# Cross-attention block with residual, then a layer-normalised gated-Gelu feed-forward with residual

A Trainium2 kernel in raw Bass, and a series of changes to it. Each change is traced through the code, then its result is given.

Each of the 8 passes handles two batches: a loop of 20 `SLOTS` runs attention for pass `p` beside the down-projection of pass `p - 1` and the projections of pass `p + 1`, and a loop of 8 `UNITS` then runs the gated up-projection beside the next pass's `scores`. PE issues the matmuls and transposes into eight PSUM banks named `A`, `T`, `O` and `G`. ACT takes the high parts, exponentials and Gelu; the vector engine takes low parts, maxima, norms and products; Pool takes the remainders, inverse roots and weight clamps. SP loads weight chunks into reused places such as `st0` and `st1` once the earlier chunk there has been converted. Every bank, slot and chunk is handed over by counting semaphores that grow across passes.

## The inputs

The reference program's inputs, by name, type and shape:

~~~text
x: float32 [16, 128, 512]
ctx_2048: float32 [16, 128, 512]
L0_xattn_Wq: float32 [512, 512]
L0_xattn_Wk: float32 [128, 512]
L0_xattn_Wv: float32 [128, 512]
L0_xattn_Wfc: float32 [512, 512]
L0_xattn_bfc: float32 [512]
L0_ffn_w_gating: float32 [2, 512, 2048]
L0_ffn_w_linear: float32 [2048, 512]
~~~

## The kernel

This version passes the check below. Parts that the changes do not touch are left out, as marked.

~~~python
from contextlib import ExitStack
import concourse.bass as bass
from concourse import mybir
F32 = mybir.dt.float32
F32R = mybir.dt.float32r
F16 = mybir.dt.float16
BF16 = mybir.dt.bfloat16
FP8 = mybir.dt.float8e4
ALU = mybir.AluOpType
ACT = mybir.ActivationFunctionType
AX_X = mybir.AxisListType.X
AX_XY = mybir.AxisListType.XY
P = 128
D = 512
KT = D // P
BATCHES = 16
SEQ = 128
NB = 2
TOK = NB * SEQ
NP = BATCHES // NB
RING = 3
HEADS, GROUPS, HD = 32, 8, 16
HPG = HEADS // GROUPS
PAIRS = GROUPS // 2
HIDDEN = 2048
HT = HIDDEN // P
EPS = 1e-5
FP8_MAX = 240.0
QUARTER = HD ** -0.5
TILES = NB * GROUPS
LAG = 3
PBUF = LAG + 1
P32BUF = 3
VPARTS = 3
VW = VPARTS * HD + 1
UHEADS = 2 * HPG
USES = HEADS // UHEADS
SUMS = NB * USES
CHUNK = 1024
MAX_ROWS = 2
SROWS = 96
UH = 4
UPB = HT // UH
UNITS = NB * UPB
W_KV, W_Q, W_FC, W_GATE, W_LIN = 0, 1, 3, 5, 5 + HT
CHUNKS = W_LIN + HT // 2
W_EARLY, W_CAST_SLOTS = 4, 4
W_CLAMPED = [c for c in range(W_GATE, CHUNKS) if c < W_GATE + 8 or c > W_LIN]
W_LATE = len(W_CLAMPED) - W_EARLY - W_CAST_SLOTS
W_LATE_SPLIT = -4
W_DVE = [c for c in range(W_GATE, CHUNKS) if c not in W_CLAMPED]
W_PLACE = (["st0", "st1", "q0", "q1", "q2", "q3", "x", "p", "st0", "st1", "q0", "q1", "q2"]
           + ["q3", "x", "st0", "st1", "q0", "q1", "q2", "q3"]
           + ["x", "st0", "st1", "st0", "st1", "st0", "st1", "st0"])
W_FIRST_LOADS = 8
SLOTS = TILES + LAG + 1
S_SCORES = {True: {0: 2, 1: 2, 2: 2, 3: 2}, False: {}}
S_MAX = {True: 5, False: 0}
S_K = {True: 5, False: 1}
S_V = {True: (6, 7), False: (2, 3)}
S_X = {True: (8, 9), False: (4, 5)}
S_Q = {True: (10, 11, 12, 13), False: (6, 7, 8, 9)}
S_NORM = {True: 4, False: 0}
TURN_OUT, PROJECT_OUT, RESIDUAL, TURN_X2 = 11, (12, 13), 14, 17
DOWN = [(0, 1, 3), (0, 3, 5), (0, 5, 7), (0, 7, 9), (0, 9, 11), (0, 11, 13), (0, 13, 15), (0, 15, 16)]
FINISH = (9, 17)
CHUNK_SLOT = dict(enumerate(W_DVE))
# ... lines 68 to 80 left out
A_AT, A_SEQ = bank_sequence()
def xattn_ffn_kernel(nc, x_d, ctx_d, w_d, bfc_d, out_d):
    ctx = ExitStack()
    with ctx:
        def sb(name, shape, dt):
            return ctx.enter_context(nc.sbuf_tensor(name, shape, dt))
        def sem(name):
            return ctx.enter_context(nc.semaphore(name))
# ... lines 89 to 108 left out
        with nc.sbuf_tensor("raw", [P, 2, PAIRS, CHUNK], F32) as raw:
# ... lines 110 to 125 left out
        x2T = sb("x2T", [P, NB, KT, P], FP8)
        gate = sb("gate", [P, 2, UH * SEQ], BF16)
        ff = sb("ff", [P, 2, UH * SEQ], BF16)
        prod = sb("prod", [P, 2, UH * SEQ], BF16)
# ... lines 130 to 138 left out
        bank = [ctx.enter_context(nc.psum_tensor(f"bank{i}", [P, D], F32)) for i in range(8)]
        A, T, O, G = bank[0:2], bank[2:4], bank[4:6], bank[6:8]
        up_bank = [(G[0], G[1]), (O[0], O[1])]
        out_bank = [(G[0], G[0], G[0]), (T[0], T[1], T[0])]
        x_in = [[sem(f"x_in{r}{i}") for i in range(NB)] for r in range(RING)]
        c_in = sem("c_in")
        w_in = {name: sem(f"w_in_{name}") for name in dict.fromkeys(W_PLACE)}
        b_in = sem("b_in")
        k_stacked = sem("k_stacked")
        q_stacked = [sem(f"q_stacked{h}") for h in range(PAIRS)]
        m_stacked = [sem(f"m_stacked{i}") for i in range(NB)]
        stored = [sem(f"stored{i}") for i in range(NB)]
        parity_ok, filled, consts, sel_in, ident8_ok = (
            sem("parity_ok"), sem("filled"), sem("consts"), sem("sel_in"), sem("ident8_ok"))
        w_hi, w_lo, w_clamp, w_cast, w_conv = sem("w_hi"), sem("w_lo"), sem("w_clamp"), sem("w_cast"), sem("w_conv")
        c_hi, c_lo = sem("c_hi"), sem("c_lo")
        stat1, mv1_ok, var1_ok, rstd1_ok, xn_ok = (
            sem("stat1"), sem("mv1_ok"), sem("var1_ok"), sem("rstd1_ok"), sem("xn_ok"))
        xT_done, xT_hi, xT_lo = sem("xT_done"), sem("xT_hi"), sem("xT_lo")
        k_done, k_hi, k_lo = sem("k_done"), sem("k_hi"), sem("k_lo")
        v_done, v_half, v_sum, v_hi, v_rest, v_mid, v_ok = (
            sem("v_done"), sem("v_half"), sem("v_sum"), sem("v_hi"), sem("v_rest"), sem("v_mid"), sem("v_ok"))
        q_done, q_hi, q_lo = sem("q_done"), sem("q_hi"), sem("q_lo")
        xb_ok = sem("xb_ok")
        s_done, max_ok, mT_done, mrow_ok = sem("s_done"), sem("max_ok"), sem("mT_done"), sem("mrow_ok")
        st_done, p32_ok, phi_ok, plo_ok = sem("st_done"), sem("p32_ok"), sem("phi_ok"), sem("plo_ok")
        pv_done, orec_ok, osum_ok, ao_ok = sem("pv_done"), sem("orec_ok"), sem("osum_ok"), sem("ao_ok")
        aoT_done, aoT_hi, aoT_lo, fc_done = sem("aoT_done"), sem("aoT_hi"), sem("aoT_lo"), sem("fc_done")
        x1_ok, stat2, mv2_ok, var2_ok, rstd2_ok, xn2_ok, x2T_done, x2T_ok = (
            sem("x1_ok"), sem("stat2"), sem("mv2_ok"), sem("var2_ok"), sem("rstd2_ok"), sem("xn2_ok"),
            sem("x2T_done"), sem("x2T_ok"))
        gate_done, ff_done, ff_ok, gelu_ok, prod_ok, act_ok = (
            sem("gate_done"), sem("ff_done"), sem("ff_ok"), sem("gelu_ok"), sem("prod_ok"), sem("act_ok"))
        lin_done, out_ok = sem("lin_done"), sem("out_ok")
        def tok(i):
            return slice(i * SEQ, (i + 1) * SEQ)
        def chunk_place(c):
            name = W_PLACE[c]
            if name[0] == "s":
                return stage[:, int(name[2]), :]
            if name[0] == "q":
                return raw[:, 1, int(name[1]), :]
            if name == "x":
                return xr[:, 2, :, :].rearrange("p b n -> p (b n)")
            return p32[:, 0:2, :].rearrange("p b n -> p (b n)")
        def chunk_fp8(c):
            if c < W_LIN:
                return wgate8[:, c - W_GATE, :, :, :].rearrange("p k a n -> p (k a n)")
            h = 2 * (c - W_LIN)
            return wlin8[:, h:h + 2, :].rearrange("p h n -> p (h n)")
        def chunk_in(c):
            return w_in[W_PLACE[c]], 16 * W_PLACE[:c + 1].count(W_PLACE[c])
        def chunk_free(c):
            if c < W_GATE:
                return w_lo, c + 1
            return (w_cast, W_CLAMPED.index(c) + 1) if c in W_CLAMPED else (w_conv, W_DVE.index(c) + 1)
        def bank_free(key):
            kind, q = key[0], key[1]
# ... lines 197 to 207 left out
        def a_bank(*key):
            return A[A_AT[key] % 2]
        block = ctx.enter_context(nc.Block())
        @block.sync
        def _(sp):
            def load_chunk(c):
                before = [e for e in range(c) if W_PLACE[e] == W_PLACE[c]]
                if before:
                    sp.wait_ge(*chunk_free(before[-1]))
                sp.dma_start(chunk_place(c), w_d[c]).then_inc(chunk_in(c)[0], 16)
# ... lines 218 to 223 left out
            def load_ctx(q):
                if q:
                    sp.wait_ge(c_lo, 2 * q)
                sp.dma_start(cin[:, :, :], ctx_d[q]).then_inc(c_in, 16)
            def stack_k(q):
                sp.wait_ge(k_lo, 2 * (q + 1))
                if q >= 2:
                    sp.wait_ge(st_done, TILES * (q - 1))
                for hp in range(PAIRS):
                    for slot, part in enumerate((0, 0, 1)):
                        sp.dma_start(ks[32 * slot:32 * slot + 32, q % 2, hp, :, :].bitcast(F32),
                                     khl[32 * hp:32 * hp + 32, part, :, :].bitcast(F32)).then_inc(k_stacked, 16)
            def stack_q(q):
                sp.wait_ge(q_lo, 2 * (q + 1))
# ... lines 238 to 240 left out
                for hp in range(PAIRS):
                    for slot, part in enumerate((0, 1, 0)):
                        sp.dma_start(qs[32 * slot:32 * slot + 32, q % 2, hp, :, :].bitcast(F32),
                                     cq[32 * hp:32 * hp + 32, part, :, :].bitcast(F32)).then_inc(q_stacked[hp], 16)
            def stack_max(q, i):
                sp.wait_ge(mrow_ok, NB * q + i + 1)
# ... lines 247 to 250 left out
            def store(r, i):
                sp.wait_ge(out_ok, NB * r + i + 1)
                sp.dma_start(out_d[NB * r + i], xr[:, r % RING, i, :]).then_inc(stored[i], 16)
# ... lines 254 to 276 left out
            for p in range(NP):
                q = p + 1
                if q < NP:
# ... lines 280 to 283 left out
                    if p:
                        store(p - 1, 0)
                    else:
                        load_chunk(W_LIN)
                    stack_q(q)
                    if p == 0:
                        for c in range(W_LIN + 1, CHUNKS):
                            load_chunk(c)
                    else:
                        store(p - 1, 1)
                    if q + 1 < NP:
                        for i in range(NB):
                            load_x(q + 1, i)
                    stack_max(q, 0)
                else:
                    stack_max(p, 1)
                    for i in range(NB):
# ... lines 301 to 306 left out
        def _(pe):
            def three(out, a, b, first, last):
                pe.matmul(out, a[1], b[0], start=first, stop=False)
                pe.matmul(out, a[0], b[1], start=False, stop=False)
                return pe.matmul(out, a[0], b[0], start=False, stop=last)
            def take_bank(*key):
                n = A_AT[key]
                if n >= 2:
                    pe.wait_ge(*bank_free(A_SEQ[n - 2]))
# ... lines 316 to 324 left out
            def project_v(q, b):
# ... lines 326 to 328 left out
                for k in range(KT):
                    for part in (1, 0):
                        mm = pe.matmul(out, cq[:, part, k, tok(b)], wv[:, k, :, :].rearrange("p a n -> p (a n)"),
                                       start=k == 0 and part == 1, stop=k == KT - 1 and part == 0)
                if b == NB - 1:
                    mm.then_inc(v_done, 1)
            def turn_x(q, i):
                if q == 0 and i == 0:
                    pe.wait_ge(consts, 1)
                pe.wait_ge(xn_ok, NB * q + i + 1)
# ... lines 339 to 356 left out
            def scores(q, i, s):
                hp, j0 = s // 2, 2 * (s % 2)
                if i == 0 and s == 0:
                    pe.wait_ge(k_stacked, 16 * 3 * PAIRS * (q + 1))
                if i == 0 and s % 2 == 0:
                    pe.wait_ge(q_stacked[hp], 16 * 3 * (q + 1))
                take_bank("S", q, i, s)
                out = a_bank("S", q, i, s)
                for j in range(2):
                    mm = pe.matmul(out[:, 2 * SEQ * j:2 * SEQ * (j + 1)], qs[0:SROWS, q % 2, hp, j0 + j, tok(i)],
                                   ks[0:SROWS, q % 2, hp, :, tok(i)], start=True, stop=True)
                mm.then_inc(s_done, 1)
            def turn_max(q, i):
                pe.wait_ge(max_ok, TILES * q + GROUPS * (i + 1))
                take_bank("M", q, i)
                pe.transpose(a_bank("M", q, i)[:, 0:P], mneg[:, i, :].bitcast(F32), ident[:, :]).then_inc(mT_done, 1)
            def scores_t(p, n):
                i, g = divmod(n, GROUPS)
                if g == 0:
                    pe.wait_ge(m_stacked[i], 16 * MAX_ROWS * (p + 1))
                    if p == 0 and i == 0:
                        pe.wait_ge(sel_in, 1)
                if n >= 2:
                    pe.wait_ge(phi_ok, TILES * p + n - 1)
                elif p:
                    if n == 0:
                        pe.wait_ge(x2T_ok, NB * p)
                    else:
                        pe.wait_ge(x1_ok, NB * p)
                rows = slice(0, SROWS + MAX_ROWS)
                pe.matmul(T[n % 2][:, :], ks[rows, p % 2, g // 2, g % 2, tok(i)], qs[rows, p % 2, g // 2, :, tok(i)],
                          start=True, stop=True).then_inc(st_done, 1)
            def weigh_values(p, n):
                i, g = divmod(n, GROUPS)
                m = n // 2
                if n == 0:
                    pe.wait_ge(v_ok, p + 1)
                if n % 2 == 0:
                    if m >= 2:
                        pe.wait_ge(ao_ok, SUMS * p + m - 1)
                    elif p:
                        pe.wait_ge(gelu_ok, UNITS * p)
                        pe.wait_ge(ff_ok, UNITS * p)
                pe.wait_ge(plo_ok, TILES * p + n + 1)
                for j in range(HPG):
                    c = (HPG * (n % 2) + j) * VW
                    out = O[m % 2][:, c:c + VW]
                    pe.matmul(out, plo[:, (TILES * p + n) % PBUF, j * SEQ:(j + 1) * SEQ], vt[:, p % 2, i, g, :],
                              start=True, stop=False)
                    mm = pe.matmul(out, phi[:, (TILES * p + n) % PBUF, j * SEQ:(j + 1) * SEQ], vt[:, p % 2, i, g, :],
                                   start=False, stop=True)
                mm.then_inc(pv_done, 1)
            def turn_out(p, i):
                if i == 0:
                    if p:
                        pe.wait_ge(out_ok, NB * (p - 1) + 1)
                else:
                    pe.wait_ge(phi_ok, TILES * p + TILES - 1)
                pe.wait_ge(ao_ok, SUMS * p + USES * (i + 1))
                for k in range(KT):
                    mm = pe.transpose(out_bank[i][0][:, k * P:(k + 1) * P], ao[:, i, k * P:(k + 1) * P], ident[:, :])
                mm.then_inc(aoT_done, 1)
            def project_out(p, i, lo, hi):
                if lo == 0:
                    if p == 0 and i == 0:
                        pe.wait_ge(w_lo, W_FC + 2)
                    if i:
                        pe.wait_ge(phi_ok, TILES * (p + 1))
                    pe.wait_ge(aoT_lo, NB * p + i + 1)
                for k in range(lo, hi):
                    mm = three(out_bank[i][1][:, :], [aoT[:, h, k, :] for h in range(2)],
                               [wfc[:, h, k, :] for h in range(2)], k == 0, k == KT - 1)
                if hi == KT:
                    mm.then_inc(fc_done, 1)
            def turn_x2(p, i):
                if p == 0 and i == 0:
                    pe.wait_ge(ident8_ok, 1)
                if i == 0:
                    pe.wait_ge(x1_ok, NB * p + 1)
                pe.wait_ge(xn2_ok, NB * p + i + 1)
                for k in range(KT):
                    mm = pe.matmul(out_bank[i][2][:, k * P:(k + 1) * P], xn2[:, i, k * P:(k + 1) * P], ident8[:, :],
                                   start=True, stop=True)
                mm.then_inc(x2T_done, 1)
            def up(p, k, part):
                i, v = divmod(k, UPB)
                u = UNITS * p + k
                out = up_bank[k % 2][part]
                if part == 0:
                    if p == 0 and i == 0:
                        for c in range(W_GATE + UH * v, W_GATE + UH * (v + 1)):
                            pe.wait_ge(*chunk_free(c))
                    pe.wait_ge(x2T_ok, NB * p + i + 1)
                if k >= 2:
                    pe.wait_ge(ff_ok if part else gelu_ok, u - 1)
                elif k == 1:
                    pe.wait_ge(ao_ok, SUMS * (p + 1))
                elif part and p:
                    pe.wait_ge(out_ok, NB * p)
                for h in range(UH):
                    for kk in range(KT):
                        mm = pe.matmul(out[:, h * SEQ:(h + 1) * SEQ], wgate8[:, UH * v + h, kk, part, :], x2T[:, i, kk, :],
                                       start=kk == 0, stop=kk == KT - 1)
                mm.then_inc(ff_done if part else gate_done, 1)
            def down(r, i, lo, hi):
                if lo == 0:
                    if r == 0 and i == 0:
                        pe.wait_ge(w_conv, len(W_DVE))
                        pe.wait_ge(w_cast, len(W_CLAMPED))
                    pe.wait_ge(act_ok, UNITS * r + UPB * (i + 1))
                    if i == 0:
                        pe.wait_ge(gelu_ok, UNITS * (r + 1) - 1)
                    else:
                        pe.wait_ge(ff_ok, UNITS * (r + 1) - 1)
                for h in range(lo, hi):
                    mm = pe.matmul(G[i][:, :], act8[:, i, h, :], wlin8[:, h, :], start=h == 0, stop=h == HT - 1)
                if hi == HT:
                    mm.then_inc(lin_done, 1)
            def prepare(q, n):
                first = q == 1
                if n == S_K[first]:
                    project_k(q)
                for b in range(NB):
                    if n == S_V[first][b]:
                        project_v(q, b)
                for i in range(NB):
                    if n == S_X[first][i]:
                        turn_x(q, i)
                for j in range(HPG):
# ... lines 486 to 497 left out
            for p in range(NP):
                first, q = p == 0, p + 1
                n_scores = 0
                for n in range(SLOTS):
# ... lines 502 to 505 left out
                    n_scores += S_SCORES[first].get(n, 0)
                    if p and n < TILES:
                        r_i, g = divmod(n, GROUPS)
                        lo, hi = 2 * g, 2 * g + 2
                        down(p - 1, r_i, lo, hi)
                    if n >= LAG and n - LAG < TILES:
                        weigh_values(p, n - LAG)
                    if n == S_MAX[first]:
                        turn_max(p, 1)
                    if q < NP:
                        prepare(q, n)
                    if n == TURN_OUT:
                        turn_out(p, 0)
                    for half in range(2):
                        if n == PROJECT_OUT[half]:
                            project_out(p, 0, 2 * half, 2 * half + 2)
                    if n == TURN_X2:
                        turn_x2(p, 0)
                for k in range(UNITS):
                    up(p, k, 0)
                    if q < NP:
                        if k == UNITS // 2:
                            turn_max(q, 0)
                        scores(q, *divmod(2 * k, GROUPS))
                    if k == 1:
                        project_out(p, 1, 0, 2)
                    if k == 3:
                        turn_x2(p, 1)
                    up(p, k, 1)
                    if k == 0:
                        turn_out(p, 1)
                    if q < NP:
                        scores(q, *divmod(2 * k + 1, GROUPS))
                    if k == 1:
                        project_out(p, 1, 2, KT)
            for i in range(NB):
                down(NP - 1, i, 0, HT)
        @block.scalar
        def _(act):
            def weight_hi(c, pairs):
                act.wait_ge(*chunk_in(c))
                for dst, src in pairs:
                    ins = act.copy(dst, src)
                ins.then_inc(w_hi, 1)
            def square_hi(c, w, h):
                weight_hi(c, [(w[:, 0, 2 * h:2 * h + 2, :], chunk_place(c).rearrange("p (k n) -> p k n", k=2))])
            def chunk_cast(c):
                act.wait_ge(w_clamp, W_CLAMPED.index(c) + 1)
                act.activation(chunk_fp8(c), chunk_place(c), ACT.Copy, saturate=False).then_inc(w_cast, 1)
            def context_hi(q, h):
                if h == 0:
                    act.wait_ge(c_in, 16 * (q + 1))
                    if q:
                        for hp in range(PAIRS):
                            act.wait_ge(q_stacked[hp], 16 * 3 * q)
                act.copy(cq[:, 0, 2 * h:2 * h + 2, :], cin[:, 2 * h:2 * h + 2, :]).then_inc(c_hi, 1)
            def keys_hi(q):
                if q == 0:
# ... lines 564 to 570 left out
            def values_half(q):
                act.wait_ge(v_done, q + 1)
                act.copy(vhalf[:, :, :], a_bank("V", q)[:, :].rearrange("p (b a n) -> p b a n", b=NB, a=2)[:, :, 1, :]).then_inc(v_half, 1)
            def values_hi(q):
                act.wait_ge(v_sum, q + 1)
                act.copy(vt[:, q % 2, :, :, 0:HD], vsum[:, :, :].rearrange("p b (g d) -> p b g d", g=GROUPS)).then_inc(v_hi, 1)
            def values_mid(q):
                act.wait_ge(v_rest, q + 1)
                act.copy(vt[:, q % 2, :, :, HD:2 * HD],
                         vrest[:, :, :].rearrange("p b (g d) -> p b g d", g=GROUPS)).then_inc(v_mid, 1)
            def xT_high(q, i):
                act.wait_ge(xT_done, NB * q + i + 1)
                if q and i == 0:
                    act.wait_ge(q_done, 2 * q)
                act.copy(xT[:, 0, :, tok(i)], a_bank("X", q, i)[:, :].rearrange("p (k n) -> p k n", k=KT)).then_inc(xT_hi, 1)
            def queries_hi(q, h):
                act.wait_ge(q_done, 2 * q + h + 1)
                act.copy(cq[:, 0, 2 * h:2 * h + 2, :],
                         a_bank("Q", q, h)[:, :].rearrange("p (j n) -> p j n", j=2)).then_inc(q_hi, 1)
            def max_rows(q, i):
                act.wait_ge(mT_done, NB * q + i + 1)
                if q:
                    act.wait_ge(m_stacked[i], 16 * MAX_ROWS * q)
                act.copy(mrow[:, i, :], a_bank("M", q, i)[0:32, 0:P]).then_inc(mrow_ok, 1)
            def weights(p, n):
                e = TILES * p + n
                act.wait_ge(st_done, e + 1)
                if e >= P32BUF:
                    act.wait_ge(plo_ok, e - P32BUF + 1)
                act.activation(p32[:, e % P32BUF, :], T[n % 2][:, :], ACT.Exp, scale=QUARTER).then_inc(p32_ok, 1)
                if e >= PBUF:
                    act.wait_ge(pv_done, e - PBUF + 1)
                act.activation(phi[:, e % PBUF, :], T[n % 2][:, :], ACT.Exp, scale=QUARTER).then_inc(phi_ok, 1)
            def out_hi(p, i):
                b = NB * p + i
                act.wait_ge(aoT_done, b + 1)
                if b:
                    act.wait_ge(fc_done, b)
                act.copy(aoT[:, 0, :, :], out_bank[i][0][:, :].rearrange("p (k n) -> p k n", k=KT)).then_inc(aoT_hi, 1)
            def x2_out(p, i):
                act.wait_ge(x2T_done, NB * p + i + 1)
                if p:
                    act.wait_ge(ff_done, UNITS * (p - 1) + UPB * (i + 1))
                act.activation(x2T[:, i, :, :], out_bank[i][2][:, :].rearrange("p (k n) -> p k n", k=KT), ACT.Copy,
                               saturate=False).then_inc(x2T_ok, 1)
            def gate_out(p, k):
                u = UNITS * p + k
                act.wait_ge(gate_done, u + 1)
                if u >= 2:
                    act.wait_ge(prod_ok, u - 1)
                act.activation(gate[:, u % 2, :], up_bank[k % 2][0][:, :], ACT.Gelu_apprx_tanh).then_inc(gelu_ok, 1)
            def ff_out(p, k):
                u = UNITS * p + k
                act.wait_ge(ff_done, u + 1)
                act.copy(ff[:, u % 2, :], up_bank[k % 2][1][:, :]).then_inc(ff_ok, 1)
            def gelu_table():
                act.activation(spare[:, :], parity[:, 0:1], ACT.Gelu_apprx_tanh)
            def exp_table():
                act.activation(spare[:, :], parity[:, 0:1], ACT.Exp)
            def select_rows():
                act.wait_ge(consts, 1)
                for b in range(2):
                    for hp in range(PAIRS):
                        for i in range(NB):
                            ins = act.copy(ks[SROWS:P, b, hp, :, tok(i)], max_sel[SROWS:P, :, :])
                ins.then_inc(sel_in, 1)
                act.activation(ident8[:, :], ident[:, :], ACT.Copy, saturate=False).then_inc(ident8_ok, 1)
            half = KT * P
            act.wait_ge(parity_ok, 1)
            exp_table()
            weight_hi(W_KV, [(wk[:, 0, :, :], chunk_place(W_KV)[:, 0:half].rearrange("p (k n) -> p k n", k=KT)),
                             (wv[:, :, 0, :], chunk_place(W_KV)[:, half:2 * half].rearrange("p (k n) -> p k n", k=KT))])
            for i in range(NB):
# ... lines 644 to 658 left out
            select_rows()
            for c in W_CLAMPED[0:W_EARLY]:
                chunk_cast(c)
            max_rows(0, 0)
            for p in range(NP):
                first, q = p == 0, p + 1
                for n in range(SLOTS):
                    if n < TILES:
                        weights(p, n)
                    if n == S_MAX[first]:
                        max_rows(p, 1)
                    if first and n < W_CAST_SLOTS:
                        chunk_cast(W_CLAMPED[W_EARLY + n])
                    if q < NP:
                        if n == S_K[first]:
# ... lines 674 to 676 left out
                        if n == S_V[first][1] + 1:
                            values_hi(q)
                        for i in range(NB):
                            if n == S_X[first][i]:
                                xT_high(q, i)
                        if n == S_V[first][1] + 3:
                            values_mid(q)
                        for h in range(2):
                            if n == S_Q[first][2 * h + 1]:
                                queries_hi(q, h)
                    if n == TURN_OUT:
                        out_hi(p, 0)
                    if n == TILES - 1:
                        gelu_table()
                    if n == TURN_X2:
                        x2_out(p, 0)
                for k in range(UNITS):
                    gate_out(p, k)
                    if k == 3:
                        x2_out(p, 1)
                    ff_out(p, k)
                    if k == 0:
                        out_hi(p, 1)
                    if first and k < W_LATE:
                        chunk_cast(W_CLAMPED[k - W_LATE])
                    if q < NP:
                        if k == UNITS // 2:
                            max_rows(q, 0)
                        if q + 1 < NP and k in (5, 6):
                            context_hi(q + 1, k - 5)
                if q < NP:
                    exp_table()
        @block.vector
        def _(dve):
            def low(dst, src, high):
                return dve.tensor_tensor(dst, src, high.bitcast(F32), ALU.subtract)
            def weight_lo(c, triples):
                dve.wait_ge(w_hi, c + 1)
                for dst, src, high in triples:
                    ins = low(dst, src, high)
                ins.then_inc(w_lo, 1)
            def square_lo(c, w, h):
                rows = slice(2 * h, 2 * h + 2)
                weight_lo(c, [(w[:, 1, rows, :], chunk_place(c).rearrange("p (k n) -> p k n", k=2), w[:, 0, rows, :])])
            def chunk(c):
                dve.wait_ge(*chunk_in(c))
                dve.tensor_scalar(chunk_fp8(c), chunk_place(c), FP8_MAX, -FP8_MAX, ALU.min, ALU.max,
                                  saturate=False).then_inc(w_conv, 1)
            def context_lo(q, h):
                dve.wait_ge(c_hi, 2 * q + h + 1)
                rows = slice(2 * h, 2 * h + 2)
                low(cq[:, 1, rows, :], cin[:, rows, :], cq[:, 0, rows, :]).then_inc(c_lo, 1)
# ... lines 729 to 743 left out
            def keys_lo(q):
                dve.wait_ge(k_hi, 2 * (q + 1))
                for a in range(2):
                    dve.scalar_tensor_tensor(khl[:, 1, a, :], a_bank("K", q)[:, 0:TOK], parity[:, a:a + 1],
                                             khl[:, 0, a, :].bitcast(F32), ALU.mult, ALU.subtract).then_inc(k_lo, 1)
            def values_sum(q):
                dve.wait_ge(v_half, q + 1)
                dve.tensor_tensor(vsum[:, :, :], a_bank("V", q)[:, :].rearrange("p (b a n) -> p b a n", b=NB, a=2)[:, :, 0, :],
                                  vhalf[:, :, :], ALU.add).then_inc(v_sum, 1)
            def xT_low(q, i):
                dve.wait_ge(xT_hi, NB * q + i + 1)
                low(xT[:, 1, :, tok(i)], a_bank("X", q, i)[:, :].rearrange("p (k n) -> p k n", k=KT),
                    xT[:, 0, :, tok(i)]).then_inc(xT_lo, 1)
            def queries_lo(q, h):
                dve.wait_ge(q_hi, 2 * q + h + 1)
                rows = slice(2 * h, 2 * h + 2)
                low(cq[:, 1, rows, :], a_bank("Q", q, h)[:, :].rearrange("p (j n) -> p j n", j=2),
                    cq[:, 0, rows, :]).then_inc(q_lo, 1)
            def maxima(q, i, s):
                hp, j0 = s // 2, 2 * (s % 2)
                dve.wait_ge(s_done, TILES * q + GROUPS * i + s + 1)
                if q and s == 0:
                    dve.wait_ge(mT_done, NB * (q - 1) + i + 1)
                dst = mneg[:, i, 0:HEADS].rearrange("p (a r j) -> p a r j", a=2, r=PAIRS)
                dve.tensor_reduce(dst[:, :, hp, j0:j0 + 2].rearrange("p a j -> p j a"),
                                  a_bank("S", q, i, s)[:, :].rearrange("p (j a k) -> p j a k", j=2, a=2),
                                  AX_X, ALU.max, negate=True).then_inc(max_ok, 1)
            def orec(b):
                return O[b][:, UHEADS * VW:UHEADS * VW + UHEADS].rearrange("p (h o) -> p h o", o=1)
# ... lines 773 to 781 left out
            def divide(p, m):
                i, u = divmod(m, USES)
                b = m % 2
                if u == 0 and p:
                    dve.wait_ge(aoT_done, NB * (p - 1) + i + 1)
                dve.wait_ge(osum_ok, SUMS * p + m + 1)
# ... lines 788 to 791 left out
            def out_lo(p, i):
                dve.wait_ge(aoT_hi, NB * p + i + 1)
                low(aoT[:, 1, :, :], out_bank[i][0][:, :].rearrange("p (k n) -> p k n", k=KT), aoT[:, 0, :, :]).then_inc(aoT_lo, 1)
            def residual(p, i):
                b = NB * p + i
                x1 = xr[:, p % RING, i, :]
                dve.wait_ge(xb_ok, b + 1)
                dve.wait_ge(fc_done, b + 1)
                dve.tensor_tensor(x1, x1, out_bank[i][1][:, :], ALU.add).then_inc(x1_ok, 1)
                dve.wait_ge(x1_ok, b + 1)
                dve.bn_stats(bn2[:, i, :], x1).then_inc(stat2, 1)
                dve.wait_ge(stat2, b + 1)
                dve.bn_aggr(mv2[:, i, :], bn2[:, i, :]).then_inc(mv2_ok, 1)
                dve.wait_ge(mv2_ok, b + 1)
                dve.tensor_scalar(var2[:, i:i + 1], mv2[:, i, 1:2], EPS, None, ALU.add).then_inc(var2_ok, 1)
            def norm2_apply(p, i):
                dve.wait_ge(rstd2_ok, NB * p + i + 1)
                dve.tensor_scalar(xn2[:, i, :], xr[:, p % RING, i, :], mv2[:, i, 0:1], rstd2[:, i:i + 1],
                                  ALU.subtract, ALU.mult, saturate=False).then_inc(xn2_ok, 1)
            def product(p, k):
                u = UNITS * p + k
                dve.wait_ge(gelu_ok, u + 1)
                dve.wait_ge(ff_ok, u + 1)
                dve.tensor_tensor(prod[:, u % 2, :], gate[:, u % 2, :], ff[:, u % 2, :], ALU.mult).then_inc(prod_ok, 1)
            def act_fp8(p, k):
                i, v = divmod(k, UPB)
                u = UNITS * p + k
                if p and v == 0:
                    dve.wait_ge(lin_done, NB * (p - 1) + i + 1)
                dve.wait_ge(prod_ok, u + 1)
                dve.tensor_scalar(act8[:, i, UH * v:UH * (v + 1), :].rearrange("p h n -> p (h n)"), prod[:, u % 2, :],
                                  FP8_MAX, -FP8_MAX, ALU.min, ALU.max, saturate=False).then_inc(act_ok, 1)
            def finish(r, i):
                x1 = xr[:, r % RING, i, :]
                dve.wait_ge(lin_done, NB * r + i + 1)
                dve.tensor_tensor(x1, x1, G[i][:, :], ALU.add).then_inc(out_ok, 1)
# ... lines 828 to 852 left out
            for p in range(NP):
                first, q = p == 0, p + 1
                n_scores = 0
                for n in range(SLOTS + 1):
# ... lines 857 to 859 left out
                    m, odd = divmod(n - LAG - 1, 2)
                    if odd and 0 <= m < SUMS:
                        sums(p, m)
                    if q < NP:
# ... lines 864 to 874 left out
                        for h in range(2):
                            if n == S_Q[first][2 * h + 1] + 1:
                                queries_lo(q, h)
                    if odd and 0 <= m < SUMS:
                        divide(p, m)
                    if first and n in CHUNK_SLOT:
                        chunk(CHUNK_SLOT[n])
                    if n == TURN_OUT + 1:
                        out_lo(p, 0)
                    if n == RESIDUAL:
                        residual(p, 0)
                    if n == RESIDUAL + 2:
                        norm2_apply(p, 0)
                    for i in range(NB):
                        if p and n == FINISH[i]:
                            finish(p - 1, i)
                for k in range(UNITS):
                    if q < NP:
                        maxima(q, *divmod(2 * k, GROUPS))
                    if k:
                        product(p, k - 1)
                        act_fp8(p, k - 1)
                    if k == 2:
                        norm2_apply(p, 1)
                    if k == 0:
                        out_lo(p, 1)
                    if q < NP:
                        maxima(q, *divmod(2 * k + 1, GROUPS))
                    if k == 1:
                        residual(p, 1)
                    if q + 1 < NP and k in (6, 7):
                        context_lo(q + 1, k - 6)
                product(p, UNITS - 1)
                act_fp8(p, UNITS - 1)
            for i in range(NB):
                finish(NP - 1, i)
        @block.gpsimd
        def _(pool):
            def norm_rstd(q):
                pool.wait_ge(var1_ok, q + 1)
                pool.tensor_tensor(rstd1[:, :], var1[:, :], half_neg[:, :], ALU.pow).then_inc(rstd1_ok, 1)
            def norm2_rstd(p, i):
                pool.wait_ge(var2_ok, NB * p + i + 1)
                pool.tensor_tensor(rstd2[:, i:i + 1], var2[:, i:i + 1], half_neg[:, 0:1], ALU.pow).then_inc(rstd2_ok, 1)
            def values_rest(q):
                pool.wait_ge(v_hi, q + 1)
                pool.tensor_tensor(vrest[:, :, :].rearrange("p b (g d) -> p b g d", g=GROUPS),
                                   vsum[:, :, :].rearrange("p b (g d) -> p b g d", g=GROUPS),
                                   vt[:, q % 2, :, :, 0:HD], ALU.subtract).then_inc(v_rest, 1)
            def values_low(q):
                pool.wait_ge(v_mid, q + 1)
                pool.tensor_tensor(vt[:, q % 2, :, :, 2 * HD:3 * HD], vrest[:, :, :].rearrange("p b (g d) -> p b g d", g=GROUPS),
                                   vt[:, q % 2, :, :, HD:2 * HD], ALU.subtract).then_inc(v_ok, 1)
            def weights_lo(p, n):
                e = TILES * p + n
                pool.wait_ge(phi_ok, e + 1)
                pool.tensor_tensor(plo[:, e % PBUF, :], p32[:, e % P32BUF, :], phi[:, e % PBUF, :],
                                   ALU.subtract).then_inc(plo_ok, 1)
            def add_bias(q, i):
                x1 = xr[:, q % RING, i, :]
                if q == 0 and i == 0:
                    pool.wait_ge(b_in, 16)
                pool.wait_ge(xn_ok, NB * q + i + 1)
                pool.tensor_tensor(x1, x1, bias[:, :], ALU.add).then_inc(xb_ok, 1)
            def chunk_clamp(c):
                pool.wait_ge(*chunk_in(c))
                pool.tensor_scalar(chunk_place(c), chunk_place(c), FP8_MAX, -FP8_MAX, ALU.min, ALU.max).then_inc(w_clamp, 1)
# ... lines 942 to 955 left out
            for i in range(NB):
                add_bias(0, i)
            chunk_clamp(W_GATE)
            chunk_clamp(W_GATE + 1)
            values_rest(0)
            chunk_clamp(W_GATE + 2)
            values_low(0)
            for c in W_CLAMPED[3:W_EARLY + W_CAST_SLOTS]:
                chunk_clamp(c)
            for p in range(NP):
                first, q = p == 0, p + 1
                for n in range(SLOTS):
                    if n < TILES:
                        weights_lo(p, n)
                    if q < NP:
                        if n == S_NORM[first]:
                            norm_rstd(q)
                        if n == S_V[first][1] + 2:
                            values_rest(q)
                        if n == S_V[first][1] + 4:
                            values_low(q)
                    if n == RESIDUAL:
                        norm2_rstd(p, 0)
                if q < NP:
                    for i in range(NB):
                        add_bias(q, i)
                if first:
                    for c in W_CLAMPED[-W_LATE:W_LATE_SPLIT]:
                        chunk_clamp(c)
                norm2_rstd(p, 1)
                if first:
                    for c in W_CLAMPED[W_LATE_SPLIT:]:
                        chunk_clamp(c)
def kernel(**inputs):
    import numpy as np
    import concourse.bacc as bacc
    from concourse.bass_utils import run_bass_kernel_spmd
    def host(name):
        return np.asarray(inputs[name])
    x = host("x")
    ctx = host("ctx_2048").reshape(NP, TOK, KT, P).transpose(0, 3, 2, 1)
    wk = host("L0_xattn_Wk").T.reshape(KT, P, P).transpose(1, 0, 2)
    wv = host("L0_xattn_Wv").T.reshape(KT, P, P).transpose(1, 0, 2)
    wq = host("L0_xattn_Wq").reshape(GROUPS, HPG, HD, KT, P).transpose(4, 3, 1, 0, 2)
    wfc = host("L0_xattn_Wfc").T.reshape(KT, P, D).transpose(1, 0, 2)
    gate = host("L0_ffn_w_gating").reshape(2, KT, P, HT, P).transpose(3, 2, 1, 0, 4)
    lin = host("L0_ffn_w_linear").reshape(HT // 2, 2, P, D).transpose(0, 2, 1, 3)
    w = np.concatenate([
        np.concatenate([wk.reshape(1, P, -1), wv.reshape(1, P, -1)], axis=2),
        wq.reshape(P, 2, CHUNK).transpose(1, 0, 2),
        wfc.reshape(P, 2, CHUNK).transpose(1, 0, 2),
        gate.reshape(HT, P, CHUNK),
        lin.reshape(HT // 2, P, CHUNK),
    ])
    arrays = {"x": x, "ctx": ctx, "w": w, "bfc": host("L0_xattn_bfc")}
    arrays = {f"in_{k}": np.ascontiguousarray(v) for k, v in arrays.items()}
    nc = bacc.Bacc("TRN2", target_bir_lowering=False, num_devices=1)
    args = [nc.dram_tensor(k, v.shape, mybir.dt.from_np(v.dtype), kind="ExternalInput").ap() for k, v in arrays.items()]
    out = nc.dram_tensor("out", (BATCHES, SEQ, D), F32, kind="ExternalOutput").ap()
    xattn_ffn_kernel(nc, *args, out)
    r = run_bass_kernel_spmd(nc, [arrays], core_ids=[0])
    return r.results[0]["out"]
~~~

## The check

Each version is built for the chip and then run in the instruction-level simulator with its race detector on. The run must end, and the outputs must be finite and agree with the reference within bounds. A version can fail by a data race (a PSUM bank conflict among them), a semaphore race, a deadlock, NaN or inf, wrong values, a read of memory that it has not written, or a refusal by the build. The simulator fills memory that was never written with NaN and refuses most reads of bytes that still belong to an earlier tile.

## Change 1, to the kernel above

~~~diff
--- before.py
+++ after.py
@@ -167,8 +167,8 @@
         x1_ok, stat2, mv2_ok, var2_ok, rstd2_ok, xn2_ok, x2T_done, x2T_ok = (
             sem("x1_ok"), sem("stat2"), sem("mv2_ok"), sem("var2_ok"), sem("rstd2_ok"), sem("xn2_ok"),
             sem("x2T_done"), sem("x2T_ok"))
-        gate_done, ff_done, ff_ok, gelu_ok, prod_ok, act_ok = (
-            sem("gate_done"), sem("ff_done"), sem("ff_ok"), sem("gelu_ok"), sem("prod_ok"), sem("act_ok"))
+        gate_done, ff_done, gate_ok, ff_ok, gelu_ok, prod_ok, act_ok = (
+            sem("gate_done"), sem("ff_done"), sem("gate_ok"), sem("ff_ok"), sem("gelu_ok"), sem("prod_ok"), sem("act_ok"))
         lin_done, out_ok = sem("lin_done"), sem("out_ok")
         def tok(i):
             return slice(i * SEQ, (i + 1) * SEQ)
@@ -465,7 +465,7 @@
                         pe.wait_ge(w_cast, len(W_CLAMPED))
                     pe.wait_ge(act_ok, UNITS * r + UPB * (i + 1))
                     if i == 0:
-                        pe.wait_ge(gelu_ok, UNITS * (r + 1) - 1)
+                        pe.wait_ge(gate_ok, UNITS * (r + 1) - 1)
                     else:
                         pe.wait_ge(ff_ok, UNITS * (r + 1) - 1)
                 for h in range(lo, hi):
@@ -618,11 +618,13 @@
                 act.wait_ge(gate_done, u + 1)
                 if u >= 2:
                     act.wait_ge(prod_ok, u - 1)
-                act.activation(gate[:, u % 2, :], up_bank[k % 2][0][:, :], ACT.Gelu_apprx_tanh).then_inc(gelu_ok, 1)
+                act.copy(gate[:, u % 2, :], up_bank[k % 2][0][:, :]).then_inc(gate_ok, 1)
             def ff_out(p, k):
                 u = UNITS * p + k
                 act.wait_ge(ff_done, u + 1)
                 act.copy(ff[:, u % 2, :], up_bank[k % 2][1][:, :]).then_inc(ff_ok, 1)
+                act.wait_ge(gate_ok, u + 1)
+                act.activation(gate[:, u % 2, :], gate[:, u % 2, :], ACT.Gelu_apprx_tanh).then_inc(gelu_ok, 1)
             def gelu_table():
                 act.activation(spare[:, :], parity[:, 0:1], ACT.Gelu_apprx_tanh)
             def exp_table():
~~~

Each gate block now leaves PSUM by a plain `act.copy` counted on the new `gate_ok`, `ff_out` applies the Gelu in place in `gate` and raises `gelu_ok`, and `down` awaits `gate_ok` for `G[0]`. Two things are to be checked: whether the `gate_ok` count in `down` covers the last read of `G[0]`, and whether `product` reads a `gate` slot only after its in-place Gelu.

`up_bank` gives even `k` the pair `(G[0], G[1])`, so in pass r the last gate half in `G[0]` is `k = 6`, unit 8r + 6. Its copy is number 8r + 7 on `gate_ok`, and `down` waits for `UNITS * (r + 1) - 1` = 8r + 7. The copy of `k = 7` cannot stand in for it, since `ff_out` of `k = 6` first holds ACT at `act.wait_ge(gate_ok, u + 1)`. The Gelu touches SBUF alone, so the count covers the last read.

`product` waits for `gelu_ok` at u + 1, raised once per unit by the Gelu in `ff_out`, behind the wait for that unit's copy. ScalarE's queue is strict FIFO (the Trainium skill, PSUM page), so u + 1 includes this slot's Gelu. The slot's next copy waits until `prod_ok` counts the product two units back.

`up` and `weigh_values` still await `gelu_ok`, which implies the copy. In `up`, u - 1 needs the `ff_done` of unit u - 2, issued two trips earlier, so PE is never held by its own later work.

Verdict: it passes the check.

Result: the version passed the check.

## Change 2, to the kernel above

~~~diff
--- before.py
+++ after.py
@@ -47,7 +47,6 @@
 W_EARLY, W_CAST_SLOTS = 4, 4
 W_CLAMPED = [c for c in range(W_GATE, CHUNKS) if c < W_GATE + 8 or c > W_LIN]
 W_LATE = len(W_CLAMPED) - W_EARLY - W_CAST_SLOTS
-W_LATE_SPLIT = -4
 W_DVE = [c for c in range(W_GATE, CHUNKS) if c not in W_CLAMPED]
 W_PLACE = (["st0", "st1", "q0", "q1", "q2", "q3", "x", "p", "st0", "st1", "q0", "q1", "q2"]
            + ["q3", "x", "st0", "st1", "q0", "q1", "q2", "q3"]
@@ -528,16 +527,16 @@
                             turn_max(q, 0)
                         scores(q, *divmod(2 * k, GROUPS))
                     if k == 1:
-                        project_out(p, 1, 0, 2)
-                    if k == 3:
-                        turn_x2(p, 1)
+                        turn_out(p, 1)
                     up(p, k, 1)
-                    if k == 0:
-                        turn_out(p, 1)
                     if q < NP:
                         scores(q, *divmod(2 * k + 1, GROUPS))
                     if k == 1:
+                        project_out(p, 1, 0, 2)
+                    if k == 2:
                         project_out(p, 1, 2, KT)
+                    if k == 3:
+                        turn_x2(p, 1)
             for i in range(NB):
                 down(NP - 1, i, 0, HT)
         @block.scalar
@@ -613,14 +612,12 @@
                     act.wait_ge(ff_done, UNITS * (p - 1) + UPB * (i + 1))
                 act.activation(x2T[:, i, :, :], out_bank[i][2][:, :].rearrange("p (k n) -> p k n", k=KT), ACT.Copy,
                                saturate=False).then_inc(x2T_ok, 1)
-            def gate_out(p, k):
+            def up_out(p, k):
                 u = UNITS * p + k
                 act.wait_ge(gate_done, u + 1)
                 if u >= 2:
                     act.wait_ge(prod_ok, u - 1)
                 act.activation(gate[:, u % 2, :], up_bank[k % 2][0][:, :], ACT.Gelu_apprx_tanh).then_inc(gelu_ok, 1)
-            def ff_out(p, k):
-                u = UNITS * p + k
                 act.wait_ge(ff_done, u + 1)
                 act.copy(ff[:, u % 2, :], up_bank[k % 2][1][:, :]).then_inc(ff_ok, 1)
             def gelu_table():
@@ -691,14 +688,13 @@
                     if n == TURN_X2:
                         x2_out(p, 0)
                 for k in range(UNITS):
-                    gate_out(p, k)
+                    up_out(p, k)
+                    if first and k < W_LATE:
+                        chunk_cast(W_CLAMPED[k - W_LATE])
+                    if k == 1:
+                        out_hi(p, 1)
                     if k == 3:
                         x2_out(p, 1)
-                    ff_out(p, k)
-                    if k == 0:
-                        out_hi(p, 1)
-                    if first and k < W_LATE:
-                        chunk_cast(W_CLAMPED[k - W_LATE])
                     if q < NP:
                         if k == UNITS // 2:
                             max_rows(q, 0)
@@ -895,13 +891,13 @@
                         product(p, k - 1)
                         act_fp8(p, k - 1)
                     if k == 2:
-                        norm2_apply(p, 1)
-                    if k == 0:
                         out_lo(p, 1)
                     if q < NP:
                         maxima(q, *divmod(2 * k + 1, GROUPS))
-                    if k == 1:
+                    if k == 3:
                         residual(p, 1)
+                    if k == 4:
+                        norm2_apply(p, 1)
                     if q + 1 < NP and k in (6, 7):
                         context_lo(q + 1, k - 6)
                 product(p, UNITS - 1)
@@ -980,12 +976,9 @@
                     for i in range(NB):
                         add_bias(q, i)
                 if first:
-                    for c in W_CLAMPED[-W_LATE:W_LATE_SPLIT]:
+                    for c in W_CLAMPED[-W_LATE:]:
                         chunk_clamp(c)
                 norm2_rstd(p, 1)
-                if first:
-                    for c in W_CLAMPED[W_LATE_SPLIT:]:
-                        chunk_clamp(c)
 def kernel(**inputs):
     import numpy as np
     import concourse.bacc as bacc
~~~

The second batch's `turn_out`-to-`turn_x2` chain moves to later points of the `UNITS` loop, `gate_out` and `ff_out` merge, and all late clamps precede `norm2_rstd(p, 1)`. Two things are to be checked: whether every `s_done` awaited before `norm2_apply(p, 1)` comes from `scores` issued ahead of `turn_x2(p, 1)`, and whether the late `chunk_clamp` calls can finish without work that needs `norm2_rstd(p, 1)`.

`turn_x2(p, 1)` stands in PE trip 3, behind `scores` 0 to 7. `norm2_apply(p, 1)` stands in vector trip 4, behind maxima 8 and 9, which for q = 1 await `s_done` 25 and 26 from PE trip 4. So this place closes a circle.

Chunk 28 is loaded only when `w_cast` reaches 13, from ACT trip 4, behind `x2_out(p, 1)` in trip 3. That awaits `turn_x2(p, 1)`, hence `norm2_rstd(p, 1)`, which Pool issues after clamping chunk 28. This is a second circle.

An earlier circle stops both engines first. In trip 1 of p = 0, PE reaches `project_out(p, 1, 0, 2)`, which awaits `aoT_lo` 2. `out_lo(p, 1)` raises it in vector trip 2, behind the maximum of tile 4, which awaits `s_done` 16 + 4 + 1 = 21. That tile's `scores` are in PE trip 2, behind `project_out`. The vector queue is strict FIFO and matmuls start in program order (the Trainium skill, PSUM page). ACT then lacks `gate_done` 3, so chunk 24 is never cast and chunk 26 never loads for Pool.

Verdict: it deadlocks.

Result: the version deadlocked.

~~~text
DeadlockException: Deadlock detected!
simulate(): machine quiescent with 30 timeline(s) still parked — deadlock:
  core 0 I-1005: parked on DeviceAcquire { device: Engine { engine: PE, component: WAIT_STAGE }, role: OTHER, parts: DeviceParts { mask: 65535, mode: 0 } }
  core 0 I-1005: parked on SemWait { wait: SyncWait { sync_type: semaphore, id: 173, ant_name: Some("aoT_lo"), wait_mode: sem_ge_imm, wait_value: Some(2), wait_reg: None }, receive_overhead_ns: 29 }
  core 0 I-1006: parked on DeviceAcquire { device: Engine { engine: PE, component: WAIT_STAGE }, role: OTHER, parts: DeviceParts { mask: 65535, mode: 0 } }
  core 0 I-1007: parked on DeviceAcquire { device: Engine { engine: PE, component: WAIT_STAGE }, role: OTHER, parts: DeviceParts { mask: 65535, mode: 0 } }
[cut]
~~~

## Change 3, on top of change 1

~~~diff
--- before.py
+++ after.py
@@ -395,7 +395,7 @@
                     if m >= 2:
                         pe.wait_ge(ao_ok, SUMS * p + m - 1)
                     elif p:
-                        pe.wait_ge(gelu_ok, UNITS * p)
+                        pe.wait_ge(gate_ok, UNITS * p)
                         pe.wait_ge(ff_ok, UNITS * p)
                 pe.wait_ge(plo_ok, TILES * p + n + 1)
                 for j in range(HPG):
~~~

In `weigh_values`, the first two uses of the `O` banks in a later pass now wait for `gate_ok` instead of `gelu_ok`, at the same count `UNITS * p`. Two things are to be checked: whether the copy counted by `gate_ok` is the last read of `O[0]` before `weigh_values` writes it, and whether `ff_ok` alone covers the last read of `O[1]`.

For `n` = 0, `m` is 0 and `weigh_values` writes `O[0]`. `up_bank` gives odd `k` the pair `(O[0], O[1])`, so the last gate half of pass p - 1 in `O[0]` is `k = 7`. Its `act.copy` reads that bank and is number 8p on `gate_ok`, the awaited `UNITS * p`. No copy of pass p can replace it in the count: `gate_out(p, 0)` needs `gate_done` 8p + 1, and PE issues `up(p, 0, 0)` after the whole `SLOTS` loop. The Gelu that raises `gelu_ok` reads and writes `gate` in SBUF, which `weigh_values` never touches. The copy is therefore the read that matters.

For `n` = 2, `m` is 1 and the target is `O[1]`. The copy in `ff_out(p - 1, 7)` reads `up_bank[1][1]`, which is `O[1]`, and is number 8p on `ff_ok`. `ff_out(p, 0)` needs `ff_done` 8p + 1, also issued after the loop, so `ff_ok` at 8p includes the last read of `O[1]`. Each count is reached, since ACT makes eight copies of each kind per pass.

Verdict: it passes the check.

Result: the version passed the check.

## Change 4, on top of change 1

~~~diff
--- before.py
+++ after.py
@@ -448,7 +448,7 @@
                             pe.wait_ge(*chunk_free(c))
                     pe.wait_ge(x2T_ok, NB * p + i + 1)
                 if k >= 2:
-                    pe.wait_ge(ff_ok if part else gelu_ok, u - 1)
+                    pe.wait_ge(ff_ok if part else gate_ok, u - 1)
                 elif k == 1:
                     pe.wait_ge(ao_ok, SUMS * (p + 1))
                 elif part and p:
~~~

For `k >= 2`, the gate half of `up` now waits for `gate_ok` instead of `gelu_ok`, at the same count `u - 1`. Two things are to be checked: whether `gate_ok` at `u - 1` covers the last read of the bank `up_bank[k % 2][0]` that `up` overwrites, and whether `gate[:, u % 2, :]` stays protected until `product` has read it when `up` starts earlier.

Units `u` and u - 2 share `up_bank[k % 2][0]`. The read of unit u - 2 is the `act.copy` in `gate_out`, number u - 1 on `gate_ok`, and `up` awaits u - 1. The copy of unit u - 1 cannot take its place in the count: ACT comes to it after `ff_out` of unit u - 2, which itself stops at `act.wait_ge(gate_ok, u + 1)`, for that unit u - 1. The in-place Gelu works in `gate`, in SBUF, so after the copy the bank has no reader. The wait covers the last read, and the copy needs only work that PE issued earlier.

`up` writes PSUM; the slot `gate[:, u % 2, :]` is written by ACT. However early `up` runs, `gate_out` of unit u waits for `prod_ok` at u - 1. The vector engine raises that after `product` of unit u - 2 has read the slot, and `act_fp8` of that unit waits for the same count before the next product begins. That `product` waited for `gelu_ok` u - 1, hence for the slot's Gelu, so read and overwrite stay apart.

Verdict: it passes the check.

Result: the version passed the check.

## Change 5, on top of change 4

~~~diff
--- before.py
+++ after.py
@@ -395,7 +395,7 @@
                     if m >= 2:
                         pe.wait_ge(ao_ok, SUMS * p + m - 1)
                     elif p:
-                        pe.wait_ge(gelu_ok, UNITS * p)
+                        pe.wait_ge(gate_ok, UNITS * p)
                         pe.wait_ge(ff_ok, UNITS * p)
                 pe.wait_ge(plo_ok, TILES * p + n + 1)
                 for j in range(HPG):
@@ -618,7 +618,7 @@
                 act.wait_ge(gate_done, u + 1)
                 if u >= 2:
                     act.wait_ge(prod_ok, u - 1)
-                act.copy(gate[:, u % 2, :], up_bank[k % 2][0][:, :]).then_inc(gate_ok, 1)
+                act.activation(gate[:, u % 2, :], up_bank[k % 2][0][:, :], ACT.Gelu_apprx_tanh).then_inc(gelu_ok, 1)
             def ff_out(p, k):
                 u = UNITS * p + k
                 act.wait_ge(ff_done, u + 1)
~~~

`weigh_values` now waits for `gate_ok` instead of `gelu_ok`, and `gate_out` applies the Gelu straight from PSUM and raises `gelu_ok`, while `ff_out` keeps its wait and its in-place Gelu. Two things are to be checked: whether `gate_ok` still reaches the counts that `ff_out`, `up`, `down` and `weigh_values` await, and whether each `gate` slot gets one Gelu and one `gelu_ok` increment.

The line that the diff replaces in `gate_out` is the one that carries `.then_inc(gate_ok, 1)`; the new line carries `.then_inc(gelu_ok, 1)`. `gate_ok` therefore stays at 0. `ff_out(0, 0)` copies `ff`, raises `ff_ok`, and stops at `act.wait_ge(gate_ok, u + 1)`, which is 1. ACT goes no further.

Behind that wait on ACT stand `out_hi(0, 1)` and the cast of chunk 22. Without the first, `aoT_hi` stays at 1 and the vector engine's `out_lo(0, 1)` waits for 2; `aoT_lo` then stays at 1, so PE stops in `project_out(0, 1, 0, 2)`. Without the cast, `w_cast` stays at 8, SP's load of chunk 24 into `st0` waits for 9, and Pool waits for that chunk. Later, `up` at `k = 2`, `down` and `weigh_values` would await `gate_ok` 1, 7 and 8 in vain.

The slot is wrong as well: Gelu would be applied twice, and `gelu_ok` would rise by 2 per unit against the u + 1 of `product`. The second Gelu stands behind the `gate_ok` wait, so the stop is met first.

Verdict: it deadlocks.

Result: the version deadlocked.

~~~text
DeadlockException: Deadlock detected!
simulate(): machine quiescent with 56 timeline(s) still parked — deadlock:
  core 0 I-1000: parked on DeviceAcquire { device: Engine { engine: PE, component: WAIT_STAGE }, role: OTHER, parts: DeviceParts { mask: 65535, mode: 0 } }
  core 0 I-1001: parked on DeviceAcquire { device: Engine { engine: PE, component: WAIT_STAGE }, role: OTHER, parts: DeviceParts { mask: 65535, mode: 0 } }
  core 0 I-1002: parked on DeviceAcquire { device: Engine { engine: PE, component: WAIT_STAGE }, role: OTHER, parts: DeviceParts { mask: 65535, mode: 0 } }
  core 0 I-1003: parked on DeviceAcquire { device: Engine { engine: PE, component: ISSUE_QUEUE }, role: OTHER, parts: DeviceParts { mask: 65535, mode: 0 } }
[cut]
~~~

## Change 6, on top of change 3

~~~diff
--- before.py
+++ after.py
@@ -448,7 +448,7 @@
                             pe.wait_ge(*chunk_free(c))
                     pe.wait_ge(x2T_ok, NB * p + i + 1)
                 if k >= 2:
-                    pe.wait_ge(ff_ok if part else gelu_ok, u - 1)
+                    pe.wait_ge(ff_ok if part else gate_ok, u - 1)
                 elif k == 1:
                     pe.wait_ge(ao_ok, SUMS * (p + 1))
                 elif part and p:
@@ -465,7 +465,7 @@
                         pe.wait_ge(w_cast, len(W_CLAMPED))
                     pe.wait_ge(act_ok, UNITS * r + UPB * (i + 1))
                     if i == 0:
-                        pe.wait_ge(gate_ok, UNITS * (r + 1) - 1)
+                        pe.wait_ge(gelu_ok, UNITS * (r + 1) - 1)
                     else:
                         pe.wait_ge(ff_ok, UNITS * (r + 1) - 1)
                 for h in range(lo, hi):
~~~

For `k >= 2`, the gate half of `up` now waits for `gate_ok` instead of `gelu_ok`, and `down` for `i == 0` waits for `gelu_ok` instead of `gate_ok`, both at unchanged counts. Two things are to be checked: whether `gate_ok` at `u - 1` covers the last read of `up_bank[k % 2][0]`, and whether the `gelu_ok` count in `down` is reachable and implies `G[0]` has been read.

The last reader of `up_bank[k % 2][0]` before unit `u` overwrites it is the `act.copy` of unit u - 2, number u - 1 on `gate_ok`, and `up` awaits u - 1. ACT reaches the copy of unit u - 1 only after `ff_out` of unit u - 2 has itself seen `gate_ok` at u - 1, so the count cannot be made up without the right copy. The Gelu reads `gate`, not the bank. The wait covers the read.

`down(r, 0, ...)` awaits `gelu_ok` 8r + 7. That count requires the Gelu of unit 8r + 6 or a later one, and each Gelu stands behind a `gate_ok` wait of its own unit number plus one, so at least 8r + 7 copies have ended. Those include `k = 6`, the last gate half in `G[0]`.

ACT raises `gelu_ok` eight times per pass. Unit 6 needs `gate_done` and `ff_done` at 8r + 7, which PE issues in the `UNITS` loop of pass r, and `prod_ok` at 8r + 5. PE reaches `down(r, 0, ...)` only after that loop, so the wait ends.

Verdict: it passes the check.

Result: the version passed the check.
